# A change to a kernel

A Trainium2 kernel in raw Bass. Each change is traced through the code before it is run; then its result is given, and at the end why.

## The inputs

The reference program's inputs, by name, type and shape:

~~~text
x: float32 [16, 128, 256]
ctx_2048: float32 [16, 128, 256]
mask_Bx1xSxS_fk0: float32 [16, 1, 128, 128]
g_xattn: float32 [2]
g_ffn: float32 [2]
L0_xattn_theta_w: float32 [64, 128]
L0_xattn_theta_b: float32 [64]
L0_xattn_phi_w: float32 [64, 128]
L0_xattn_phi_b: float32 [64]
L0_xattn_g_w: float32 [64, 128]
L0_xattn_g_b: float32 [64]
L0_xattn_ln_gamma: float32 [64, 256]
L0_xattn_ln_beta: float32 [64, 256]
L0_xattn_out_w: float32 [128, 64]
L0_xattn_out_b: float32 [128]
L0_ffn_gate_w: float32 [64, 256]
L0_ffn_w_gate: float32 [64, 256, 176]
L0_ffn_w_up: float32 [64, 256, 176]
L0_ffn_w_down: float32 [64, 176, 256]
L0_ffn_sw_gate: float32 [256, 352]
L0_ffn_sw_up: float32 [256, 352]
L0_ffn_sw_down: float32 [352, 256]
L1_xattn_Wq: float32 [256, 256]
L1_xattn_Wk: float32 [256, 256]
L1_xattn_Wv: float32 [256, 256]
L1_xattn_Wo: float32 [256, 256]
L1_xattn_gate: float32 [1, 32, 1, 1]
L1_ffn_gate_weight: float32 [8, 256]
L1_ffn_w1: float32 [8, 256, 256]
L1_ffn_w2: float32 [8, 256, 256]
~~~

## The kernel

This version passes the check below. Parts that the changes do not touch are left out, as marked.

~~~python
import concourse.bass as bass
from concourse import mybir
from contextlib import ExitStack
import numpy as np
F32 = mybir.dt.float32
BF16 = mybir.dt.bfloat16
U32 = mybir.dt.uint32
I32 = mybir.dt.int32
ACT = mybir.ActivationFunctionType
ALU = mybir.AluOpType
AX = mybir.AxisListType
P = 128
B, S, H = 16, 128, 256
TOK = B * S
HC = H // P
LAT = 64
# ... lines 17 to 22 left out
NH, HD = 32, 8
# ... lines 24 to 26 left out
EPS = 1e-5
# ... lines 28 to 30 left out
W1 = 4
# ... lines 32 to 35 left out
    def one(self):
        self.n += 1
        return 1
# ... lines 39 to 41 left out
def rsqrt(nc, dve, done, count, y, v, half, t):
    vec = nc.vector
    vec.tensor_scalar(t.bitcast(I32), v.bitcast(I32), 1, None, ALU.arith_shift_right).then_inc(done, count.one())
    dve.wait_ge(done, count.n)
    vec.tensor_scalar(y.bitcast(I32), t.bitcast(I32), -1.0, float(RSQRT_MAGIC), ALU.mult, ALU.add).then_inc(done, count.one())
    dve.wait_ge(done, count.n)
    for _ in range(3):
        vec.scalar_tensor_tensor(t, y, -0.5, y, ALU.mult, ALU.mult).then_inc(done, count.one())
        dve.wait_ge(done, count.n)
        vec.tensor_tensor(half, t, v, ALU.mult).then_inc(done, count.one())
        dve.wait_ge(done, count.n)
        vec.scalar_tensor_tensor(y, half, 1.5, y, ALU.add, ALU.mult).then_inc(done, count.one())
        dve.wait_ge(done, count.n)
def build(nc, x, ctx, ctxT, mask, gates, theta_w, theta_b, phi_w, phi_b, g_w, g_b, gamma, beta, out_w, out_b,
# ... lines 56 to 60 left out
    with ExitStack() as whole:
# ... lines 62 to 65 left out
        pb = [whole.enter_context(nc.psum_tensor(f"bank{i}", [P, 512], F32)) for i in range(8)]
        X = sb("X", [P, B, H])
# ... lines 68 to 70 left out
        tanh_g = sb("tanh_g", [P, 4])
# ... lines 72 to 74 left out
        rs_t, rs_h = sb("rs_t", [P, W1]), sb("rs_h", [P, W1])
# ... lines 76 to 82 left out
        dve_done, pool_done = sem("dve_done"), sem("pool_done")
        one_ready = sem("one_ready")
        pe_passed, pool_passed = sem("pe_passed"), sem("pool_passed")
        consts_in, zero_made, zero_out = sem("consts_in"), sem("zero_made"), sem("zero_out")
        tanh_made, hgate_made, shared_in = sem("tanh_made"), sem("hgate_made"), sem("shared_in")
        def which_slots(nc, pool, count, p):
# ... lines 89 to 91 left out
            nc.gpsimd.tensor_scalar(iota_t[:, :], iota_t[:, :], float(P), None, ALU.add).then_inc(pool_done, count.one())
# ... lines 93 to 100 left out
        with ExitStack() as ph:
# ... lines 102 to 104 left out
            thw, phw, gw = (sb(n, [P, LAT], where=ph) for n in ("thw", "phw", "gw"))
            thb, phb = (sb(n, [LAT, 1], where=ph) for n in ("thb", "phb"))
            gb = sb("gb", [P, 2, LAT], where=ph)
            gam, bet = (sb(n, [LAT, H], where=ph) for n in ("gam", "bet"))
            ow, ob = sb("ow", [LAT, P], where=ph), sb("ob", [P, 1], where=ph)
            mean64 = sb("mean64", [LAT, LAT], where=ph)
# ... lines 111 to 115 left out
            wx = [sb(f"wx{p}", [P, H], where=ph) for p in range(2)]
            th = [sb(f"th{p}", [LAT, 2 * H], where=ph) for p in range(W1)]
            gx = [sb(f"gx{p}", [P, 2, LAT], where=ph) for p in range(W1)]
            pr = [sb(f"pr{p}", [P, 2, H], where=ph) for p in range(W1)]
            prT = [sb(f"prT{p}", [P, 2, H], where=ph) for p in range(W1)]
            hh = [sb(f"hh{p}", [LAT, H], where=ph) for p in range(W1)]
# ... lines 122 to 124 left out
            st = sb("st", [P, W1, 6], where=ph)
            mv = sb("mv", [P, W1, 2], where=ph)
            mvv = sb("mvv", [P, W1], where=ph)
            rstd = sb("rstd", [P, W1], where=ph)
            st2 = sb("st2", [LAT, W1, 2], where=ph)
            nmax = sb("nmax", [P, W1, 2], where=ph)
            psm = sb("psm", [P, W1, 2], where=ph)
            rin = sb("rin", [P, W1, 2], where=ph)
            t8 = sb("t8", [P, W1, 8], where=ph)
            i8 = sb("i8", [P, W1, 8], U32, where=ph)
            i8f = sb("i8f", [P, W1, 8], where=ph)
            ex = sb("ex", [P, W1, E1], where=ph)
            eq = sb("eq", [P, 2, K1, E1], where=ph)
            mf = sb("mf", [P, 2, E1], where=ph)
            mb = sb("mb", [P, W1, E1], BF16, where=ph)
# ... lines 140 to 146 stand in the diff
            s = {n: sem(n) for n in names}
            row_out = [sem(f"row_out{p}") for p in range(W1)]
            bank_a = [pb[2 * p] for p in range(W1)]
            bank_b = [pb[2 * p + 1] for p in range(W1)]
            NIT = B // W1
            with nc.Block() as block:
                @block.sync
                def _(sp):
                    def load_batches(it):
                        sp.dma_start(X[:, bass.ds(it * W1, W1), :], x[:, bass.ds(it * W1, W1), :]).then_inc(s["x_in"], 16)
                        sp.dma_start(CX[:, bass.ds(it * W1, W1), :], ctx[:, bass.ds(it * W1, W1), :]).then_inc(s["x_in"], 16)
                    load_batches(0)
                    for dst, src in ((phw, phi_w), (thw, theta_w), (gw, g_w), (thb, theta_b), (phb, phi_b), (idn, ident),
                                     (gam, gamma), (bet, beta), (ow, out_w), (ob, out_b), (upr, upper)):
                        sp.dma_start(dst[:, :], src).then_inc(consts_in, 16)
                    sp.dma_start(gb[:, :, :], g_b.rearrange("(a c l) -> a c l", a=1, c=1).to_broadcast([P, 2, LAT])).then_inc(consts_in, 16)
                    sp.dma_start(tanh_g[:, :], gates.rearrange("(a n) -> a n", a=1).to_broadcast([P, 4])).then_inc(consts_in, 16)
# ... lines 164 to 169 left out
                    def store_rows(it):
                        for p in range(W1):
                            sp.wait_ge(s["row_ready"], it * W1 + p + 1)
                            sp.dma_start(rows1[bass.ds((it * W1 + p) * P, P), :], row[:, p, :]).then_inc(row_out[p], 16)
# ... lines 174 to 193 left out
                def _(pool):
# ... lines 195 to 197 left out
                    pool.wait_ge(pool_done, did.n)
                    gp.iota(iota_c[:, :], [[1, CAP1]], base=0, channel_multiplier=0, allow_small_or_imprecise_dtypes=True).then_inc(pool_done, did.one())
                    pool.wait_ge(pool_done, did.n)
                    gp.iota(iota_t[:, :], [[1, P]], base=0, channel_multiplier=0, allow_small_or_imprecise_dtypes=True).then_inc(pool_done, did.one())
                    pool.wait_ge(pool_done, did.n)
                    gp.memset(mean64[:, :], 1.0 / LAT).then_inc(pool_done, did.one())
                    pool.wait_ge(pool_done, did.n)
                    gp.memset(ones_b[:, :], 1.0).then_inc(pool_done, did.one())
                    pool.wait_ge(pool_done, did.n)
                    pool.sem_inc(zero_made, 1)
                    pool.sem_inc(pool_done, -did.restart())
                @block.scalar
                def _(act):
# ... lines 211 to 216 stand in the diff
                            sc.activation(th[p][:, 0:H], bank_a[p][0:LAT, 0:H], ACT.Identity, bias=phb[:, 0:1])
                            sc.activation(th[p][:, H:2 * H], bank_a[p][0:LAT, H:2 * H], ACT.Identity, bias=thb[:, 0:1]).then_inc(s["pt_sb"], 1)
                        for p in range(W1):
                            act.wait_ge(s["nm_ready"], it * W1 + p + 1)
                            for c in range(2):
# ... lines 222 to 227 stand in the diff
                        for p in range(W1):
                            act.wait_ge(s["hn_ready"], it * W1 + p + 1)
                            sc.activation(hh[p][:, :], hh[p][:, :], ACT.Relu).then_inc(s["h_ready"], 1)
                        for p in range(W1):
                            act.wait_ge(s["xt_ready"], it * W1 + p + 1)
                            sc.activation(xT[p][:, :, :], bank_a[p][:, 0:H], ACT.Copy).then_inc(s["xT_sb"], 1)
                        for p in range(W1):
                            act.wait_ge(s["lnm_ready"], it * W1 + p + 1)
                            sc.activation(ex[:, p, :], bank_b[p][:, 448:512], ACT.Exp, bias=nmax[:, p, 0:1],
                                          accum_out=psm[:, p, 0:1]).then_inc(s["e_ready"], 1)
                        for p in range(W1):
                            act.wait_ge(s["gu_ready"], it * W1 + p + 1)
                            sc.activation(sg[p][:, 0:2, :], bank_a[p][:, 0:256], ACT.Silu)
                            sc.activation(sg[p][0:96, 2, :], bank_a[p][0:96, 256:384], ACT.Silu).then_inc(s["sg_ready"], 1)
# ... lines 242 to 253 stand in the diff
                    dve.wait_ge(dve_done, did.n)
                    v.memset(before[:, 0, :], 0.0).then_inc(dve_done, did.one())
                    dve.wait_ge(dve_done, did.n)
                    for _ in range(W1):
                        dve.sem_inc(s["banks_free"], 1)
                    dve.wait_ge(zero_made, 2)
                    dve.wait_ge(dve_done, did.n)
                    dve.sem_inc(dve_done, -did.restart())
# ... lines 262 to 270 stand in the diff
                    def slots_of(it, p):
                        v.tensor_tensor(G[p][:, :, :], cumc[:, p, :].unsqueeze(2).to_broadcast([P, E1, CAP1]),
                                        iota_c[:, :].unsqueeze(1).to_broadcast([P, E1, CAP1]), ALU.is_le).then_inc(s["G_ready"], 1)
                    def add_slots(it, p):
# ... lines 275 to 311 stand in the diff
                        v.scalar_tensor_tensor(mvv[0:LAT, :], mv[0:LAT, :, 1], EPS, mvv[0:LAT, :], ALU.add, ALU.subtract).then_inc(dve_done, did.one())
                        dve.wait_ge(dve_done, did.n)
                        rsqrt(nc, dve, dve_done, did, rstd[0:LAT, :], mvv[0:LAT, :], rs_h[0:LAT, :], rs_t[0:LAT, :])
                        for p in range(W1):
                            v.scalar_tensor_tensor(hh[p][:, :], bank_a[p][0:LAT, 0:H], mv[0:LAT, p, 0:1], gam[:, :], ALU.subtract, ALU.mult).then_inc(dve_done, did.one())
                            if p:
                                v.scalar_tensor_tensor(hh[p - 1][:, :], hh[p - 1][:, :], rstd[0:LAT, p - 1:p], bet[:, :], ALU.mult, ALU.add).then_inc(s["hn_ready"], 1)
                            dve.wait_ge(dve_done, did.n)
# ... lines 320 to 333 stand in the diff
                                                    ALU.subtract, ALU.mult).then_inc(s["xn2_ready"], 1)
                        for p in range(W1):
                            dve.wait_ge(s["lg_ready"], it * W1 + p + 1)
                            v.tensor_reduce(nmax[:, p, 0:1], bank_b[p][:, 448:512], axis=AX.X, op=ALU.max, negate=True).then_inc(s["lnm_ready"], 1)
                        for p in range(0, W1, 2):
                            two = slice(p, p + 2)
                            dve.wait_ge(s["e_ready"], it * W1 + p + 2)
                            v.reciprocal(rin[:, two, 0], psm[:, two, 0]).then_inc(dve_done, did.one())
                            dve.wait_ge(dve_done, did.n)
                            v.tensor_tensor(ex[:, two, :], ex[:, two, :], rin[:, two, 0:1].to_broadcast([P, 2, E1]), ALU.mult).then_inc(dve_done, did.one())
                            dve.wait_ge(dve_done, did.n)
                            v.max(t8[:, p, :], ex[:, p, :]).then_inc(dve_done, did.one())
                            v.max(t8[:, p + 1, :], ex[:, p + 1, :]).then_inc(dve_done, did.one())
# ... lines 347 to 356 left out
                            v.tensor_reduce(mf[:, :, :], eq[:, :, :, :].rearrange("p q k e -> p q e k"), axis=AX.X, op=ALU.add).then_inc(dve_done, did.one())
# ... lines 358 to 360 left out
                            dve.wait_ge(dve_done, did.n)
                            for q in range(p, p + 2):
                                v.tensor_tensor(before[:, q + 1, :], before[:, q, :], mb[:, q, :], ALU.add).then_inc(dve_done, did.one())
                                dve.wait_ge(dve_done, did.n)
                            dve.sem_inc(s["mb_ready"], 2)
                            dve.sem_inc(s["row_ready"], 2)
                        for p in range(W1):
                            dve.wait_ge(s["sg_ready"], it * W1 + p + 1)
                            v.tensor_tensor(sg[p][:, 0:2, :], sg[p][:, 0:2, :], bank_b[p][:, 0:256].rearrange("p (c t) -> p c t", c=2), ALU.mult).then_inc(dve_done, did.one())
                            v.tensor_tensor(sg[p][0:96, 2, :], sg[p][0:96, 2, :], bank_b[p][0:96, 256:384], ALU.mult).then_inc(dve_done, did.one())
                            dve.wait_ge(dve_done, did.n)
                            dve.sem_inc(s["hs_ready"], 1)
# ... lines 373 to 378 stand in the diff
                            xb = X[:, bass.ds(it * W1 + p, 1), :].rearrange("p a h -> p (a h)")
                            v.scalar_tensor_tensor(xb, bank_a[p][:, 0:H], tanh_g[:, 2:3], xb, ALU.mult, ALU.add).then_inc(dve_done, did.one())
                            dve.wait_ge(dve_done, did.n)
# ... lines 382 to 387 stand in the diff
                    dve.wait_ge(dve_done, did.n)
                    dve.sem_inc(dve_done, -did.restart())
# ... lines 390 to 396 stand in the diff
                    dve.wait_ge(dve_done, did.n)
                    v.tensor_copy(idx1[:, :], idx1f[:, :]).then_inc(dve_done, did.one())
                    dve.wait_ge(dve_done, did.n)
                    dve.wait_ge(dve_done, did.n)
                    dve.sem_inc(dve_done, -did.restart())
                @block.tensor
                def _(pe):
                    t = nc.tensor
                    pe.wait_ge(consts_in, CONSTS1)
                    pe.wait_ge(zero_made, 2)
                    def slots(it, p):
                        pe.wait_ge(s["G_ready"], it * W1 + p + 1)
                        gf = G[p][:, :, :].rearrange("p e c -> p (e c)")
                        for j in range(SLOTS1 // P):
                            last = t.matmul(bank_b[p][:, 384 + j:385 + j], gf[:, j * P:(j + 1) * P], ones_b[:, 0:1], start=True, stop=True)
                        last.then_inc(s["ix_ready"], 1)
                    with pe.Fori(0, NIT) as it:
                        for p in range(W1):
                            pe.wait_ge(s["banks_free"], it * W1 + p + 1)
                            pe.wait_ge(s["xn_ready"], it * W1 + p + 1)
                            t.matmul(bank_a[p][0:LAT, 0:H], phw[:, :], xn[p][:, :], start=True, stop=True)
                            t.matmul(bank_a[p][0:LAT, H:2 * H], thw[:, :], CX[:, bass.ds(it * W1 + p, 1), :].rearrange("p a h -> p (a h)"),
                                     start=True, stop=True).then_inc(s["pt_ready"], 1)
                            for c in range(2):
                                last = t.matmul(bank_b[p][:, c * LAT:(c + 1) * LAT], xn[p][:, c * P:(c + 1) * P], gw[:, :], start=True, stop=True)
                            last.then_inc(s["gxp_ready"], 1)
                        for p in range(W1):
                            pe.wait_ge(s["pt_sb"], it * W1 + p + 1)
                            for c in range(2):
                                last = t.matmul(bank_a[p][:, c * H:(c + 1) * H], th[p][:, H + c * P:H + (c + 1) * P], th[p][:, 0:H], start=True, stop=True)
                            last.then_inc(s["sc_ready"], 1)
                        for p in range(W1):
                            slots(it, p)
                        for p in range(W1):
                            pe.wait_ge(s["gx_sb"], it * W1 + p + 1)
                            pe.wait_ge(s["pn_ready"], it * W1 + p + 1)
                            for c in range(2):
                                for tc in range(2):
                                    last = t.transpose(bank_b[p][:, c * H + tc * P:c * H + (tc + 1) * P], pr[p][:, tc, c * P:(c + 1) * P], idn[:, :])
                            last.then_inc(s["ptr_ready"], 1)
                        for p in range(W1):
                            pe.wait_ge(s["prT_sb"], it * W1 + p + 1)
# ... lines 439 to 448 stand in the diff
                        for p in range(W1):
                            pe.wait_ge(s["xn2_ready"], it * W1 + p + 1)
                            for c in range(HC):
                                last = t.transpose(bank_a[p][:, c * P:(c + 1) * P], row[:, p, c * P:(c + 1) * P], idn[:, :])
                            last.then_inc(s["xt_ready"], 1)
                        pe.wait_ge(shared_in, 16 * 4)
                        for p in range(W1):
                            pe.wait_ge(s["xT_sb"], it * W1 + p + 1)
                            for c in range(HC):
                                last = t.matmul(bank_b[p][:, 448:512], xT[p][:, c, :], g1w[:, c, :], start=c == 0, stop=c == HC - 1)
                            last.then_inc(s["lg_ready"], 1)
                        for k, banks in enumerate((bank_a, bank_b)):
# ... lines 461 to 469 left out
                        for p in range(W1):
                            pe.wait_ge(s["hs_ready"], it * W1 + p + 1)
                            pe.wait_ge(s["mb_ready"], it * W1 + p + 1)
                            t.matmul(bank_b[p][:, 448:512], upr[:, :], mb[:, p, :], start=True, stop=False)
                            t.matmul(bank_b[p][:, 448:512], ones_b[:, :], before[:, p, :], start=False, stop=True).then_inc(s["cum_ready"], 1)
                            for j, (o, m) in enumerate(ISC):
                                last = t.matmul(bank_a[p][:, 0:H], sg[p][0:m, j, :], sdn[0:m, j, :], start=j == 0, stop=j == 2)
# ... lines 477 to 480 left out
        with ExitStack() as ph:
# ... lines 482 to 500 left out
            with nc.Block() as block:
                @block.sync
                def _(sp):
                    sp.dma_start(qrt[:, :], quarter).then_inc(consts_in, 16)
                    with sp.Fori(1, NIT) as it:
                        for r in range(R2):
                            sp.wait_ge(s["ug_ready"], (it - 1) * R2 + r + 1)
                            sp.dma_start(wgu_sb[r][:, :, :, :], w_gu[:, bass.ds((it * R2 + r) * 4, 4), :, :]).then_inc(experts_in[r], 16)
                            sp.wait_ge(s["y_ready"], (it - 1) * R2 + r + 1)
                            sp.dma_start(wd_sb[r][:, :, :, :], w_d[:, bass.ds((it * R2 + r) * 4, 4), :, :]).then_inc(down_in[r], 16)
                @block.gpsimd
                def _(pool):
# ... lines 513 to 515 left out
                    with pool.Fori(0, NIT) as it:
                        for r in range(R2):
                            pool.wait_ge(s["slots_free"], it * R2 + r + 1)
                            gp.tensor_copy(idxc[r][:, :], idx1[:, bass.ds(it * R2 + r, 1)]).then_inc(pool_done, did.one())
                            pool.wait_ge(pool_done, did.n)
                            pool.indirect_dma_start(xs[r][:, :], None, rows1, bass.IndirectOffsetOnAxis(ap=idxc[r][:, :], axis=0),
# ... lines 522 to 529 left out
                def _(act):
                    sc = nc.scalar
                    def rows(n, q):
                        act.wait_ge(s["st_ready"], n)
                        sc.activation(xsT[q][:, :, :], pb[q][:, 0:H], ACT.Copy).then_inc(s["xsT_sb"], 1)
                    def gates(n, q):
                        act.wait_ge(s["ug_ready"], n)
                        sc.activation(hm[q][:, :], pb[2 + q][:, 0:I1], ACT.Silu).then_inc(s["silu_ready"], 1)
                    def step(it, r, has1, has2):
# ... lines 539 to 542 left out
                        sc.activation(hT[q][:, :, :], pb[4 + q][0:I1H, 0:2 * P], ACT.Copy).then_inc(s["hT_sb"], 1)
# ... lines 544 to 550 left out
                def _(dve):
# ... lines 552 to 555 left out
                    def hidden(j, r, loads):
                        q = r % 2
                        dve.wait_ge(slots_in[r], loads)
                        v.tensor_tensor(w4[:, q, :], xs[r][:, bass.ds(H + j * 4, 4)], qrt[:, :], ALU.mult).then_inc(dve_done, did.one())
                        dve.wait_ge(dve_done, did.n)
                        v.tensor_reduce(ws[:, q:q + 1], w4[:, q, :], axis=AX.X, op=ALU.add).then_inc(dve_done, did.one())
# ... lines 562 to 565 left out
                    def step(it, r, has1, has2):
# ... lines 567 to 573 left out
                        part = [parts[:, bass.ds(j, 1), k, :].rearrange("p a h -> p (a h)") for k in range(3)]
# ... lines 575 to 633 left out
        with ExitStack() as ph:
# ... lines 635 to 652 left out
            pr = [sb(f"pc{i}", [P, 4, P], where=ph) for i in range(3)] + [sb("pc3", [P, 4, P], where=ph)]
# ... lines 654 to 663 left out
            st = sb("stc", [P, 2, 6], where=ph)
            mv = sb("mvc", [P, 2, 2], where=ph)
            mvv, rstd = sb("mvvc", [P, 2], where=ph), sb("rstdc", [P, 2], where=ph)
# ... lines 667 to 673 left out
            names = ["comb_ready", "comb_taken", "xc_ready", "xcT_ready", "xcT_sb", "qk_ready", "qk_sb", "ka_ready",
# ... lines 675 to 678 left out
                     "sc_ready", "nm_ready", "p_ready", "tr_ready", "evac_main", "evac_ad", "pv_done",
# ... lines 680 to 692 left out
            with nc.Block() as block:
                @block.sync
                def _(sp):
                    for dst, src in ((wq, wqkv), (wo_sb, wo), (g2w, gate2_w)):
                        sp.dma_start(dst[:, :, :], src).then_inc(consts_in, 16)
                    for dst, src in ((cosv, cos), (sinv, sin), (grp, group)):
                        sp.dma_start(dst[:, :], src).then_inc(consts_in, 16)
# ... lines 700 to 702 left out
                    def load(b, p):
                        sp.wait_ge(s["cin_free"], b + 1)
                        sp.dma_start(cT[p][:, :, :], ctxT[bass.ds(b, 1), :, :, :].rearrange("a p c t -> p (a c) t")).then_inc(ctx_in[p], 16)
                        sp.dma_start(mk[p][:, :], mask[bass.ds(b, 1), :, :].rearrange("a p k -> p (a k)")).then_inc(ctx_in[p], 16)
# ... lines 707 to 726 left out
                def _(pool):
# ... lines 728 to 739 left out
                    def rope(b):
# ... lines 741 to 749 left out
                        gp.tensor_tensor(q4, q4, r4, ALU.add).then_inc(pool_done, did.one())
# ... lines 751 to 765 left out
                    def scatter(b, p):
                        pool.wait_ge(s["sl_ready"], b + 1)
                        pool.sem_inc(pool_passed, 1)
                        pool.indirect_dma_start(rows2, bass.IndirectOffsetOnAxis(ap=sl[p][:, :], axis=0), xn4[p][:, :], None,
# ... lines 770 to 802 left out
                def _(act):
                    sc = nc.scalar
                    act.wait_ge(consts_in, CONSTS3)
                    sc.activation(hg[:, :], hg[:, :], ACT.Tanh).then_inc(hgate_made, 1)
                    act.wait_ge(s["buffers_made"], 1)
                    def hook(k, b, p, has1, end1, end2):
                        if end2 and k == 2:
                            act.wait_ge(s["x4T_ready"], b - 1)
                            sc.activation(x4T[:, :, :], mb_[:, 0:H], ACT.Copy).then_inc(s["x4T_sb"], 1)
                        if end2 and k == 5:
                            act.wait_ge(s["ln_ready"], b - 1)
                            sc.activation(e8[:, :], c8[:, :], ACT.Exp, bias=sm[:, 0:1], accum_out=sm[:, 1:2]).then_inc(s["e8_ready"], 1)
                        if k == 6 and (has1 or end2):
                            act.wait_ge(s["xcT_ready"], b + 2)
                            lo, hi = 0 if has1 else H, H + E2 if end2 else H
                            last = sc.activation(xT[:, lo:hi], mb_[:, lo:hi], ACT.Copy)
                            last.then_inc(s["xcT_sb"], 1)
                        if has1 and k == 7:
                            act.wait_ge(s["qk_ready"], b + 2)
                            sc.activation(qk[:, :, :, :], mb_[:, :], ACT.Copy).then_inc(s["qk_sb"], 1)
                        if has1 and k == 8:
                            act.wait_ge(s["ka_ready"], b + 2)
                            sc.activation(ak[:, :], mb_[:, 0:H], ACT.Copy)
                            sc.activation(vv[1 - p][1][:, :, 0:HD], mb_[:, H:2 * H].rearrange("p (h d) -> p h d", d=HD), ACT.Copy).then_inc(s["ka_sb"], 1)
                        if has1 and k == 9:
                            act.wait_ge(s["v_ready"], b + 2)
                            sc.activation(vv[1 - p][0][:, :, 0:HD], mb_[:, 0:H].rearrange("p (h d) -> p h d", d=HD), ACT.Copy)
                            sc.activation(kT[:, 1, :, :], mb_[:, H:2 * H], ACT.Copy).then_inc(s["v_sb"], 1)
                        if has1 and k == 10:
                            act.wait_ge(s["qkT_ready"], b + 2)
                            sc.activation(qT[1 - p][:, :, :], mb_[:, 0:H], ACT.Copy, scale=float(HD) ** -0.5)
                            sc.activation(kT[:, 0, :, :], mb_[:, H:2 * H], ACT.Copy).then_inc(s["qkT_sb"], 1)
                        if end1 and k == 11:
                            act.wait_ge(s["aT_ready"], b)
                            sc.activation(atT[:, :, :], mb_[:, 0:H], ACT.Copy).then_inc(s["aT_sb"], 1)
                    def evacuate(b, w):
                        if w < NM:
                            act.wait_ge(s["tr_ready"], b * U + w + 1)
                            sc.activation(prT[w % 2][:, :, :], trp[:, :], ACT.Copy).then_inc(s["evac_main"], 1)
                    def outputs(b, w):
                        act.wait_ge(s["ot_ready"], b * 4 + w // 4 + 1)
                        sc.activation(ots[w // 4 % 2][:, :, :], otb[w // 4 % 2][:, :], ACT.Copy).then_inc(s["ot_sb"], 1)
                    def turn(b, p, has1, end1, end2, first=False):
                        for u in range(U):
# ... lines 847 to 854 left out
                            for h in range(4):
                                last = sc.activation(pr[u % 4][:, h, :], score[u % 4][:, h * P:(h + 1) * P], ACT.Exp, bias=nm[:, u % 4, h:h + 1])
                            last.then_inc(s["p_ready"], 1)
# ... lines 858 to 875 left out
                def _(dve):
# ... lines 877 to 882 left out
                    def batch(b):
                        return X[:, bass.ds(b, 1), :].rearrange("p a h -> p (a h)")
                    def normalise(i, a, done, count, dst, src):
                        dve.wait_ge(done, count.n)
                        y, w, t, half = rstd[:, a:a + 1], mvv[:, a:a + 1], rs_t[:, a:a + 1], rs_h[:, a:a + 1]
                        if i == 0:
                            v.bn_stats(st[:, a, :], src).then_inc(done, count.one())
                        if i == 1:
                            v.bn_aggr(mv[:, a, :], st[:, a, :]).then_inc(done, count.one())
                        if i == 2:
                            v.tensor_scalar(w, mv[:, a, 1:2], EPS, None, ALU.add).then_inc(done, count.one())
                        if i == 3:
                            v.tensor_scalar(t.bitcast(I32), w.bitcast(I32), 1, None, ALU.arith_shift_right).then_inc(done, count.one())
                        if i == 4:
                            v.tensor_scalar(y.bitcast(I32), t.bitcast(I32), -1.0, float(RSQRT_MAGIC), ALU.mult, ALU.add).then_inc(done, count.one())
# ... lines 898 to 901 left out
                        if i in (7, 10, 13):
                            v.scalar_tensor_tensor(y, half, 1.5, y, ALU.add, ALU.mult).then_inc(done, count.one())
                        if i == 14:
                            v.tensor_scalar(dst, src, mv[:, a, 0:1], y, ALU.subtract, ALU.mult).then_inc(done, count.one())
                    def combined(b, slot):
                        if slot == 4:
                            dve.wait_ge(s["comb_ready"], b + 1)
                            v.scalar_tensor_tensor(batch(b), mb_[:, 0:H], tanh_g[:, 2:3], batch(b), ALU.mult, ALU.add).then_inc(s["norm_done"], norm.one())
# ... lines 910 to 921 left out
                    def attended(b, slot):
                        if slot == 18:
                            dve.wait_ge(s["o_taken"], b * 4 + 4)
                            v.reciprocal(rr[:, :, :], oa[:, :, :, HD]).then_inc(s["att_done"], att.one())
# ... lines 926 to 932 left out
                        if slot == 25:
                            dve.wait_ge(s["att_done"], att.n)
                            v.tensor_tensor(at[:, :, :], at[:, :, :], at2[:, :, :], ALU.add).then_inc(s["att_done"], att.one())
                            dve.wait_ge(s["att_done"], att.n)
                            dve.sem_inc(s["at_ready"], 1)
                    def projected(b, slot):
                        if slot == 40:
                            dve.wait_ge(s["wo_ready"], b + 1)
                            v.scalar_tensor_tensor(batch(b), mb_[:, 0:H], tanh_g[:, 1:2], batch(b), ALU.mult, ALU.add).then_inc(s["end_done"], end.one())
# ... lines 942 to 945 left out
                    def routed(b, p, slot):
# ... lines 947 to 973 left out
                        if slot == 18:
                            dve.wait_ge(s["e8_ready"], b + 1)
                            v.reciprocal(sm[:, 3:4], sm[:, 1:2]).then_inc(s["end_done"], end.one())
# ... lines 977 to 979 left out
                        if slot == 21:
                            dve.wait_ge(s["xcT_sb"], b + 4)
                            v.tensor_tensor(n8[:, :], xT[:, H:H + E2], m8[:, :], ALU.mult).then_inc(s["end_done"], end.one())
                            v.tensor_tensor(before2[:, :], before2[:, :], m8b[:, :], ALU.add).then_inc(s["end_done"], end.one())
                        if slot == 23:
                            dve.wait_ge(s["end_done"], end.n)
                            v.tensor_reduce(sm[:, 4:5], pe8[:, :], axis=AX.X, op=ALU.add).then_inc(s["end_done"], end.one())
                            v.tensor_reduce(sm[:, 5:6], n8[:, :], axis=AX.X, op=ALU.add).then_inc(s["end_done"], end.one())
                        if slot == 24:
                            dve.wait_ge(s["end_done"], end.n)
                            v.tensor_scalar(sm[:, 6:7], sm[:, 5:6], float(CAP2), None, ALU.is_le).then_inc(s["end_done"], end.one())
                            v.scalar_tensor_tensor(sm[:, 8:9], sm[:, 2:3], float(CAP2), sm[:, 5:6], ALU.mult, ALU.add).then_inc(s["end_done"], end.one())
                        if slot == 26:
                            dve.wait_ge(s["end_done"], end.n)
                            v.tensor_tensor(wt2[:, bass.ds(b, 1)], sm[:, 4:5], sm[:, 6:7], ALU.mult).then_inc(s["end_done"], end.one())
                            v.tensor_scalar(sm[:, 7:8], sm[:, 6:7], -SKIP, SKIP - 1.0, ALU.mult, ALU.add).then_inc(s["end_done"], end.one())
                        if slot == 27:
                            dve.wait_ge(s["end_done"], end.n)
                            v.tensor_tensor(sm[:, 8:9], sm[:, 8:9], sm[:, 7:8], ALU.add).then_inc(s["end_done"], end.one())
                        if slot == 28:
                            dve.wait_ge(s["end_done"], end.n)
                            v.tensor_copy(sl[p][:, :], sm[:, 8:9]).then_inc(s["end_done"], end.one())
                            v.tensor_scalar(slot_g[:, bass.ds(b, 1)], sm[:, 8:9], float(SLOTS2), None, ALU.min).then_inc(s["end_done"], end.one())
# ... lines 1003 to 1022 left out
                    def turn(b, p, loads, has1, end1, end2, first=False):
                        dve.wait_ge(dve_done, did.n)
                        for u in range(U):
                            dve.wait_ge(s["sc_ready"], b * U + u + 1)
                            sp4 = score[u % 4][:, :].rearrange("p (h t) -> p h t", h=4)
                            if u < NM:
                                v.tensor_tensor(sp4, sp4, mk[p][:, :].unsqueeze(1).to_broadcast([P, 4, P]), ALU.add).then_inc(dve_done, did.one())
                                small(3 * u, b, p, loads, has1, end1, end2)
                                dve.wait_ge(dve_done, did.n)
                            if u >= 4 or not first:
                                dve.wait_ge(s["p_ready"], b * U + u - 3)
                            v.tensor_reduce(nm[:, u % 4, :], sp4, axis=AX.X, op=ALU.max, negate=True).then_inc(s["nm_ready"], 1)
# ... lines 1035 to 1077 left out
                def _(pe):
# ... lines 1079 to 1087 left out
                    def hook(k, b, p, loads, has1, has2, end1, end2):
# ... lines 1089 to 1130 left out
                        if has1 and k == 10:
                            pe.wait_ge(s["v_sb"], b + 2)
                            pe.wait_ge(s["rope_ready"], b + 2)
                            for a in range(2):
                                for c in range(HC):
                                    src = qk[:, a, c * (NH // 2):(c + 1) * (NH // 2), :].rearrange("p h d -> p (h d)")
                                    last = t.transpose(mb_[:, a * H + c * P:a * H + (c + 1) * P], src, idn[:, :])
# ... lines 1138 to 1160 left out
                    def transposes(b, w, first=False):
                        pe.wait_ge(s["p_ready"], b * U + w + 1)
# ... lines 1163 to 1168 left out
                        for h in range(4):
                            last = t.transpose(trp[:, h * P:(h + 1) * P], pr[w % 4][:, h, :], idn[:, :])
# ... lines 1171 to 1188 left out
                    def turn(b, p, loads, spread, has1, has2, end1, end2, first=False):
                        pe.wait_ge(kd_in[p], spread)
                        for u in range(U):
                            if u >= 4 or not first:
                                pe.wait_ge(s["p_ready"], b * U + u - 3)
# ... lines 1194 to 1233 left out
        NY = 8
        with ExitStack() as ph:
# ... lines 1236 to 1248 left out
            with nc.Block() as block:
                @block.sync
                def _(sp):
                    with sp.Fori(0, E2 // 2 - 1) as it:
                        for q in range(2):
                            e = it * 2 + q + 2
                            sp.wait_ge(s["h_ready"], it * 2 + q + 1)
                            sp.dma_start(w1s[q][:, :, :], w1[:, bass.ds(e, 1), :, :].rearrange("p a c n -> p (a c) n")).then_inc(w1_in[q], 16)
                            sp.wait_ge(s["y_ready"], it * 2 + q + 1)
                            sp.dma_start(w2s[q][:, :, :], w2[:, bass.ds(e, 1), :, :].rearrange("p a c n -> p (a c) n")).then_inc(w2_in[q], 16)
                @block.scalar
                def _(act):
                    sc = nc.scalar
                    for q in range(2):
                        act.sem_inc(y_out[q], 32)
                    with act.Fori(0, E2 // 2) as it:
                        for q in range(2):
                            n = it * 2 + q + 1
                            act.wait_ge(s["h_ready"], n)
                            for m in range(HC):
                                last = sc.activation(mid[q][:, m, :], pb[2 + 2 * q + m][:, 0:CAP2], ACT.Gelu)
                            last.then_inc(s["h_sb"], 1)
                            act.wait_ge(s["y_sb"], n + 1)
                            act.dma_start(youts[bass.ds((it * 2 + q) * CAP2, 2 * P), :].rearrange("(c p) n -> p c n", p=P), ye[q][:, 0:2, :]).then_inc(y_out[q], 16)
                            act.dma_start(youts[bass.ds((it * 2 + q) * CAP2 + 2 * P, 64), :], ye[q][0:64, 2, :]).then_inc(y_out[q], 16)
                    with act.Fori(0, B // 2) as it:
                        act.wait_ge(s["res_ready"], it * 2 + 2)
                        act.dma_start(out[:, bass.ds(it * 2, 2), :], X[:, bass.ds(it * 2, 2), :]).then_inc(res_out, 16)
                    act.wait_ge(res_out, 16 * (B // 2))
                @block.gpsimd
                def _(pool):
                    gp, did = nc.gpsimd, Count()
                    def load_rows(e, q):
                        pool.dma_start(xe[q][:, 0:2, :], rows2[bass.ds(e * CAP2, 2 * P), :].rearrange("(c p) n -> p c n", p=P)).then_inc(rows_in[q], 16)
                        pool.dma_start(xe[q][0:64, 2, :], rows2[bass.ds(e * CAP2 + 2 * P, 64), :]).then_inc(rows_in[q], 16)
# ... lines 1284 to 1292 left out
                    with pool.Fori(0, B // NY) as it:
                        for q in range(NY):
                            pool.wait_ge(s["yg_free"], it * NY + q + 1)
                            gp.tensor_copy(sgc[q][:, :], slot_g[:, bass.ds(it * NY + q, 1)]).then_inc(pool_done, did.one())
                            pool.wait_ge(pool_done, did.n)
                            pool.indirect_dma_start(yg[q][:, :], None, youts, bass.IndirectOffsetOnAxis(ap=sgc[q][:, :], axis=0),
# ... lines 1299 to 1302 left out
                def _(dve):
# ... lines 1304 to 1307 left out
                    v.tensor_scalar(wt2g[:, :], wt2[:, :], tanh_g[:, 3:4], None, ALU.mult).then_inc(dve_done, did.one())
# ... lines 1309 to 1328 left out
                    with dve.Fori(0, B // NY) as it:
                        for q in range(NY):
                            dve.wait_ge(yg_in[q], it * 16 + 16)
                            xb = X[:, bass.ds(it * NY + q, 1), :].rearrange("p a h -> p (a h)")
                            v.scalar_tensor_tensor(xb, yg[q][:, :], wt2g[:, bass.ds(it * NY + q, 1)], xb, ALU.mult, ALU.add).then_inc(s["res_ready"], 1)
# ... lines 1334 to 1422 left out
~~~

## The check

Each version is built for the chip and then run in the instruction-level simulator with its race detector on. The run must end, and the outputs must be finite and agree with the reference within bounds. A version can fail by a data race, a semaphore race, a deadlock, NaN or inf, wrong values, a read of memory that it has not written, or a refusal by the build. The simulator fills memory that was never written with NaN and refuses most reads of bytes that still belong to an earlier tile.

## Change 1, to the kernel above

~~~diff
--- before.py
+++ after.py
@@ -140,7 +140,7 @@
             before = sb("before", [P, W1 + 1, E1], BF16, where=ph)
             cumc = sb("cumc", [P, W1, E1], BF16, where=ph)
             names = ["x_in", "xn_ready", "pt_ready", "gxp_ready", "pt_sb", "gx_sb", "sc_ready", "nm_ready",
-                     "p_ready", "pn_ready", "ptr_ready", "prT_sb", "tx_ready", "st2_ready", "mu_ready",
+                     "p_ready", "rin_ready", "pn_ready", "ptr_ready", "prT_sb", "tx_ready", "st2_ready", "mu_ready",
                      "hn_ready", "h_ready", "w_ready", "xn2_ready", "xt_ready", "xT_sb", "lg_ready", "gu_ready",
                      "lnm_ready", "e_ready", "mb_ready", "cum_ready", "G_ready", "ix_ready", "sg_ready",
                      "hs_ready", "dn_ready", "banks_free", "row_ready"]
@@ -211,6 +211,11 @@
                     sc = nc.scalar
                     act.wait_ge(consts_in, CONSTS1)
                     sc.activation(tanh_g[:, :], tanh_g[:, :], ACT.Tanh).then_inc(tanh_made, 1)
+                    def over_sum(it, p):
+                        act.wait_ge(s["rin_ready"], it * W1 + p + 1)
+                        for c in range(2):
+                            last = sc.activation(pr[p][:, c, :], pr[p][:, c, :], ACT.Copy, scale=rin[:, p, c:c + 1])
+                        last.then_inc(s["pn_ready"], 1)
                     with act.Fori(0, NIT) as it:
                         for p in range(W1):
                             act.wait_ge(s["pt_ready"], it * W1 + p + 1)
@@ -222,6 +227,9 @@
                                 last = sc.activation(pr[p][:, c, :], bank_a[p][:, c * H:(c + 1) * H], ACT.Exp,
                                                      bias=nmax[:, p, c:c + 1], accum_out=psm[:, p, c:c + 1])
                             last.then_inc(s["p_ready"], 1)
+                            if p:
+                                over_sum(it, p - 1)
+                        over_sum(it, W1 - 1)
                         for p in range(W1):
                             act.wait_ge(s["ptr_ready"], it * W1 + p + 1)
                             sc.activation(prT[p][:, :, :], bank_b[p][:, :], ACT.Copy).then_inc(s["prT_sb"], 1)
@@ -242,12 +250,14 @@
                 @block.vector
                 def _(dve):
                     v, did = nc.vector, Count()
-                    def norm_stats(src, p):
-                        v.bn_stats(st[:, p, :], src).then_inc(dve_done, did.one())
-                        dve.wait_ge(dve_done, did.n)
-                        v.bn_aggr(mv[:, p, :], st[:, p, :]).then_inc(dve_done, did.one())
-                        dve.wait_ge(dve_done, did.n)
-                        v.tensor_scalar(mvv[:, p:p + 1], mv[:, p, 1:2], EPS, None, ALU.add).then_inc(dve_done, did.one())
+                    def variances():
+                        dve.wait_ge(dve_done, did.n)
+                        for p in range(W1):
+                            v.bn_aggr(mv[:, p, :], st[:, p, :]).then_inc(dve_done, did.one())
+                        dve.wait_ge(dve_done, did.n)
+                        v.tensor_scalar(mvv[:, :], mv[:, :, 1], EPS, None, ALU.add).then_inc(dve_done, did.one())
+                        dve.wait_ge(dve_done, did.n)
+                        rsqrt(nc, dve, dve_done, did, rstd[:, :], mvv[:, :], rs_h[:, :], rs_t[:, :])
                     v.memset(idx1f[:, :], 0.0).then_inc(dve_done, did.one())
                     dve.wait_ge(dve_done, did.n)
                     v.memset(cumc[:, :, :], 2.0 * CAP1).then_inc(dve_done, did.one())
@@ -262,9 +272,8 @@
                     def norm_x(it):
                         dve.wait_ge(s["x_in"], it * 32 + 32)
                         for p in range(W1):
-                            norm_stats(X[:, bass.ds(it * W1 + p, 1), :], p)
-                        dve.wait_ge(dve_done, did.n)
-                        rsqrt(nc, dve, dve_done, did, rstd[:, :], mvv[:, :], rs_h[:, :], rs_t[:, :])
+                            v.bn_stats(st[:, p, :], X[:, bass.ds(it * W1 + p, 1), :]).then_inc(dve_done, did.one())
+                        variances()
                         for p in range(W1):
                             v.tensor_scalar(xn[p][:, :], X[:, bass.ds(it * W1 + p, 1), :], mv[:, p, 0:1], rstd[:, p:p + 1],
                                             ALU.subtract, ALU.mult).then_inc(s["xn_ready"], 1)
@@ -275,37 +284,36 @@
                         dve.wait_ge(s["ix_ready"], it * W1 + p + 1)
                         dve.wait_ge(dve_done, did.n)
                         v.tensor_tensor(idx1f[:, :], idx1f[:, :], bank_b[p][:, 384:400], ALU.add).then_inc(dve_done, did.one())
+                    def gated(it, p):
+                        xb = X[:, bass.ds(it * W1 + p, 1), :].rearrange("p a h -> p (a h)")
+                        v.scalar_tensor_tensor(xb, wx[p % 2][:, :], tanh_g[:, 0:1], xb, ALU.mult, ALU.add).then_inc(dve_done, did.one())
                     def step(it, more):
                         for p in range(W1):
                             dve.wait_ge(s["gxp_ready"], it * W1 + p + 1)
                             v.tensor_tensor(gx[p][:, :, :], bank_b[p][:, 0:2 * LAT].rearrange("p (c l) -> p c l", c=2), gb[:, :, :], ALU.add).then_inc(s["gx_sb"], 1)
-                            slots_of(it, p)
+                            if p >= 2:
+                                slots_of(it, p)
                         for p in range(W1):
                             dve.wait_ge(s["sc_ready"], it * W1 + p + 1)
                             v.tensor_reduce(nmax[:, p, :], bank_a[p][:, :].rearrange("p (c t) -> p c t", c=2), axis=AX.X, op=ALU.max, negate=True).then_inc(s["nm_ready"], 1)
                             add_slots(it, p)
                         for p in range(W1):
                             dve.wait_ge(s["p_ready"], it * W1 + p + 1)
-                            v.reciprocal(rin[:, p, :], psm[:, p, :]).then_inc(dve_done, did.one())
-                            dve.wait_ge(dve_done, did.n)
-                            for c in range(2):
-                                v.tensor_scalar(pr[p][:, c, :], pr[p][:, c, :], rin[:, p, c:c + 1], None, ALU.mult).then_inc(dve_done, did.one())
-                            dve.wait_ge(dve_done, did.n)
-                            dve.sem_inc(s["pn_ready"], 1)
+                            v.reciprocal(rin[:, p, :], psm[:, p, :]).then_inc(s["rin_ready"], 1)
                         if more:
                             norm_x(it + 1)
                         for p in range(W1):
                             dve.wait_ge(s["tx_ready"], it * W1 + p + 1)
                             v.bn_stats(st[0:LAT, p, :], bank_a[p][0:LAT, 0:H]).then_inc(dve_done, did.one())
-                            dve.wait_ge(dve_done, did.n)
+                        dve.wait_ge(dve_done, did.n)
+                        for p in range(W1):
                             v.bn_aggr(st2[:, p, :], st[0:LAT, p, :]).then_inc(dve_done, did.one())
-                            dve.wait_ge(dve_done, did.n)
-                            v.scalar_tensor_tensor(st2[:, p, 1:2], st2[:, p, 0:1], st2[:, p, 0:1], st2[:, p, 1:2], ALU.mult, ALU.add).then_inc(dve_done, did.one())
-                            dve.wait_ge(dve_done, did.n)
-                            dve.sem_inc(s["st2_ready"], 1)
-                        for p in range(W1):
-                            dve.wait_ge(s["mu_ready"], it * W1 + p + 1)
-                            v.tensor_copy(mv[0:LAT, p, :], bank_a[p][0:LAT, H:H + 2]).then_inc(dve_done, did.one())
+                        dve.wait_ge(dve_done, did.n)
+                        v.tensor_tensor(mvv[0:LAT, :], st2[:, :, 0], st2[:, :, 0], ALU.mult).then_inc(dve_done, did.one())
+                        dve.wait_ge(dve_done, did.n)
+                        v.tensor_tensor(st2[:, :, 1], mvv[0:LAT, :], st2[:, :, 1], ALU.add).then_inc(s["st2_ready"], 1)
+                        dve.wait_ge(s["mu_ready"], it + 1)
+                        v.tensor_copy(mv[0:LAT, :, :], bank_b[0][0:LAT, 0:2 * W1].rearrange("p (w t) -> p w t", t=2)).then_inc(dve_done, did.one())
                         dve.wait_ge(dve_done, did.n)
                         v.tensor_tensor(mvv[0:LAT, :], mv[0:LAT, :, 0], mv[0:LAT, :, 0], ALU.mult).then_inc(dve_done, did.one())
                         dve.wait_ge(dve_done, did.n)
@@ -320,14 +328,15 @@
                         v.scalar_tensor_tensor(hh[W1 - 1][:, :], hh[W1 - 1][:, :], rstd[0:LAT, W1 - 1:W1], bet[:, :], ALU.mult, ALU.add).then_inc(s["hn_ready"], 1)
                         for p in range(W1):
                             dve.wait_ge(s["w_ready"], it * W1 + p + 1)
-                            xb = X[:, bass.ds(it * W1 + p, 1), :]
                             v.scalar_tensor_tensor(wx[p % 2][:, :], bank_b[p][:, 0:H], ob[:, 0:1], CX[:, bass.ds(it * W1 + p, 1), :].rearrange("p a h -> p (a h)"), ALU.add, ALU.add).then_inc(dve_done, did.one())
+                            if p:
+                                gated(it, p - 1)
                             dve.wait_ge(dve_done, did.n)
-                            v.scalar_tensor_tensor(xb.rearrange("p a h -> p (a h)"), wx[p % 2][:, :], tanh_g[:, 0:1], xb.rearrange("p a h -> p (a h)"), ALU.mult, ALU.add).then_inc(dve_done, did.one())
-                            dve.wait_ge(dve_done, did.n)
-                            norm_stats(xb, p)
-                        dve.wait_ge(dve_done, did.n)
-                        rsqrt(nc, dve, dve_done, did, rstd[:, :], mvv[:, :], rs_h[:, :], rs_t[:, :])
+                        gated(it, W1 - 1)
+                        dve.wait_ge(dve_done, did.n)
+                        for p in range(W1):
+                            v.bn_stats(st[:, p, :], X[:, bass.ds(it * W1 + p, 1), :]).then_inc(dve_done, did.one())
+                        variances()
                         for p in range(W1):
                             dve.wait_ge(row_out[p], it * 16 + 16)
                             v.tensor_scalar(row[:, p, 0:H], X[:, bass.ds(it * W1 + p, 1), :], mv[:, p, 0:1], rstd[:, p:p + 1],
@@ -373,6 +382,9 @@
                         for p in range(W1):
                             dve.wait_ge(s["cum_ready"], it * W1 + p + 1)
                             v.tensor_scalar(cumc[:, p, :], bank_b[p][:, 448:512], 2.0 * CAP1, None, ALU.min).then_inc(dve_done, did.one())
+                            if 1 <= p <= 2:
+                                dve.wait_ge(dve_done, did.n)
+                                slots_of(it + 1, p - 1)
                         v.tensor_copy(before[:, 0, :], before[:, W1, :]).then_inc(dve_done, did.one())
                         for p in range(W1):
                             dve.wait_ge(s["dn_ready"], it * W1 + p + 1)
@@ -382,6 +394,8 @@
                             dve.sem_inc(s["banks_free"], 1)
                         dve.wait_ge(dve_done, did.n)
                         dve.sem_inc(dve_done, -did.restart())
+                    for p in range(2):
+                        slots_of(0, p)
                     norm_x(0)
                     dve.wait_ge(tanh_made, 1)
                     dve.wait_ge(consts_in, CONSTS1)
@@ -390,7 +404,7 @@
                     with dve.Fori(0, NIT - 1) as it:
                         step(it, True)
                     step(NIT - 1, False)
-                    for p in range(W1):
+                    for p in range(2, W1):
                         slots_of(NIT, p)
                     for p in range(W1):
                         add_slots(NIT, p)
@@ -439,10 +453,9 @@
                             for c in range(2):
                                 last = t.matmul(bank_a[p][0:LAT, 0:H], gx[p][:, c, :], prT[p][:, c, :], start=c == 0, stop=c == 1)
                             last.then_inc(s["tx_ready"], 1)
-                        for p in range(W1):
-                            pe.wait_ge(s["st2_ready"], it * W1 + p + 1)
-                            pe.sem_inc(pe_passed, 1)
-                            t.matmul(bank_a[p][0:LAT, H:H + 2], mean64[:, :], st2[:, p, :], start=True, stop=True).then_inc(s["mu_ready"], 1)
+                        pe.wait_ge(s["st2_ready"], it + 1)
+                        pe.sem_inc(pe_passed, 1)
+                        t.matmul(bank_b[0][0:LAT, 0:2 * W1], mean64[:, :], st2[:, :, :].rearrange("p w t -> p (w t)"), start=True, stop=True).then_inc(s["mu_ready"], 1)
                         for p in range(W1):
                             pe.wait_ge(s["h_ready"], it * W1 + p + 1)
                             t.matmul(bank_b[p][:, 0:H], ow[:, :], hh[p][:, :], start=True, stop=True).then_inc(s["w_ready"], 1)
~~~

### Trace

1. The hunks in order.
   - Names: adds semaphore `rin_ready`.
   - ACT: `over_sum` scales `pr[p]` in place by `rin` and increments `pn_ready`. It is called one behind the Exp.
   - DVE `variances` replaces `norm_stats` and touches `st`, `mv`, `mvv`, `rstd`.
   - `norm_x`: all `bn_stats` first, then `variances()`.
   - `step`: `slots_of(it, p)` only for p >= 2; `reciprocal` increments `rin_ready`; `st2` work is batched with one `st2_ready`; `mu` is read from `bank_b[0][0:LAT, 0:8]`.
   - `gated` is pipelined over `wx[p % 2]`.
   - The cum loop issues `slots_of(it + 1, 0)` and `(it + 1, 1)`. The prologue issues `slots_of(0, 0..1)`, the epilogue only p = 2, 3.
   - PE: one mean matmul into `bank_b[0]`, and `pe_passed` once per trip.

2. `over_sum`, order of data. ACT writes `pr[p]` by Exp, with `p_ready` on c = 1. DVE waits `p_ready >= it*4+p+1`, and the reciprocal increments `rin_ready`, for which ACT waits. The ScalarE queue is strict FIFO, and the increment fires at completion, so both Exps of p are finished when the Copy reads `pr[p]`. PE reads `pr[p]` after `pn_ready`, now on the c = 1 Copy. Next trip's Exp into `pr[p]` comes after ACT's own `ptr_ready` wait. Closed.

3. Can `over_sum` deadlock? At p = 1 ACT waits for `rin_ready` 1. DVE reaches that reciprocal after four `nm_ready` and four `add_slots`. These need `sc_ready` and `ix_ready`, which depend on `pt_sb` (all four issued by ACT earlier) and `G_ready`, not on any `p_ready`. No cycle.

4. `rin` and `psm` reuse. The later `v.reciprocal(rin[:, two, 0], ...)` overwrites `rin` in the same trip. Before it DVE has waited for `tx_ready`, which follows `prT_sb`, `ptr_ready` and `pn_ready`, so the ACT read is over. The gate Exp rewrites `psm[:, p, 0:1]` after ACT waited for `rin_ready`. The operand `scale=rin[:, p, c:c+1]` is a [128,1] fp32 pointer; the Trainium skill's ScalarE page allows scale as an immediate or such a pointer. Closed.

5. Did `pn_ready` also guard `bank_b[p]`? The transposes overwrite columns 0:512, including 384:400 that `add_slots` reads. All four `add_slots` precede the first reciprocal on DVE, a strict FIFO queue, and `rin_ready` fires on that later instruction. The order survives through DVE to ACT to PE.

6. `variances`. The wait on `dve_done` covers `bn_stats`; four `bn_aggr` are followed by a wait, then `mvv[:, :]` [128,4] from `mv[:, :, 1]` [128,4], a wait, then `rsqrt`. Readers of the old `mv` and `rstd` are earlier DVE instructions. Closed.

7. Batched `st2`. After the waited `bn_aggr`, `mvv[0:LAT]` gets mean squared, is waited for, and is added to `st2[:, :, 1]` [64,4] with `st2_ready`. PE waits `it + 1`: values 1, 2, 3, 4 over four trips, one increment each. `mu_ready` likewise. The operand is [64, 8], the output [64, 8], and the copy reads it as [64, 4, 2]; columns 2p and 2p+1 belong to p. Next trip's `bn_aggr` comes after the `mu_ready` wait. Values match the old formula.

8. Is `bank_b[0]` free for the mean? ACT's `prT` read of it is over, since PE waited `prT_sb` for all p before `tx`. The next PE write there, `ow`, waits for `h_ready`, behind `hn_ready`, behind the waited `mv` copy. The start flag clears bits with no group open. Closed. A waiter on `pe_passed`, if any, is not printed and is not judged.

9. `gated`. Trip 0 writes `wx[0]`, waited. Trip 1 writes `wx[1]`, gates p = 0 from `wx[0]`, waited. Trip 2 rewrites `wx[0]` after that wait. Trip 3 gates p = 2, waits, then `gated(it, 3)` and a wait precede `bn_stats` of X. Closed.

10. `G` counts and data. Prologue: `G_ready` = 2, after `zero_made` and the `cumc` memset were waited for. Step 0: p = 2, 3 raise it to 4, the cum loop to 6. Middle trip it = 2: enters at 10, reaches 12 by p = 3, leaves at 14. Last trip leaves at 18, and the epilogue gives 20. `slots(it, p)` waits for it*4+p+1, the order produced. In the cum loop, p = 1 waits and then reads `cumc[0]`; p = 2 reads `cumc[1]`. The old `G[0]`, `G[1]` reads by PE ended before `ix_ready`, which DVE waited for. Data is sound.

11. Did `G_ready` carry another order? Before, `slots_of(it, p)` followed the `gx[p]` add on DVE:
    `v.tensor_tensor(gx[p]..., bank_b[p][:, 0:2 * LAT]...)`.
    So PE, after `G_ready >= it*4+p+1`, could write `bank_b[p][:, 384 + j:385 + j]` only when that PSUM read was complete. Now, for p = 0 and 1, `G_ready` has its value before the trip begins: at it = 0 it is 2 while PE needs 1 and 2; at it = 1 it is 6 while PE needs 5 and 6.

12. Does another wait order them? PE between `gxp_ready` and `slots(it, 0)` waits for `banks_free` and `xn_ready` (raised by DVE before these `gx` adds), and `pt_sb` (ACT, after `pt_ready`, no DVE read involved). `gx_sb` is waited for only afterwards, before the transposes. So no path leads from the DVE read of `bank_b[0]` to the PE write of `bank_b[0]`, and the same holds for `bank_b[1]`. For p = 2 and 3 the old order remains, since `slots_of` follows `gx[p]`.

13. Are they the same memory? Columns 0:128 and 384:400 are disjoint bytes, but one 2 KiB bank and all four quadrants. The Trainium skill's PSUM page says a TensorE write and a VectorE read in one bank and quadrant collide even on disjoint columns, and asks for guards by bank. In time the pair is usually apart: PE still has projections, an ACT round trip and eight score matmuls to go, while DVE needs one short add. A checker that looks only at real overlap or bytes could miss it; one that demands order per bank reports it.

14. Post-loop `slots(NIT, 0..1)`: `slots_of(NIT, p)` follows the waited `cumc[p]` read of `bank_b[p]`, so that side is ordered. The missing order is confined to steps 11 to 13.

15. Weighing: counts, values, shapes and progress all close. The remaining fault is the unordered DVE read and PE write in `bank_b[0]` and `bank_b[1]`, first met in trip 0. It is certain as missing order and unlikely as overlap in time. The forecast is a data race of the PSUM bank kind, with a real chance of passing if the bank check goes by time or by bytes.

Verdict before the run: it fails with a data race (chance of passing: 42 in 100).

### Result

The version failed with a data race.

~~~text
PsumBankConflict: PSUM bank conflict (core 0): PE WRITE(bank1) and the earlier DVE READ(bank1) both use PSUM bank 1, partitions 0-31, and nothing orders them: the earlier instruction is DVE instruction #30 and engine PE is only synchronized with DVE instructions through #29.
Prior Instruction I-384 : DVE TensorTensor wait:S[gxp_ready]>=R[DVE_tmp_381] out=[dt.float32@gx0_set:[[128, 128], [1, 128]]] in=[dt.float32@bank1_set:[[512, 128], [1, 128]], dt.float32@gb_set:[[128, 128], [1, 128]]] op=AluOpType.add  update:S[gx_sb]++1
Current Instruction I-1139 :  PE Matmult wait:S[G_ready]>=R[PE_tmp_1070] out=[dt.float32@bank1_set+384:[[512, 128], [1, 1]]] in=[dt.bfloat16@ones_b_set:[[128, 128], [1, 1]], dt.bfloat16@shared_set+8192:[[12288, 128], [1, 128]]] start_tensor_calc=True stop_tensor_calc=True tile_size=(128, 128) tile_position=(0, 0) 
~~~

## Trying a fix

Steps 11 to 13 found it: `bank1` is `bank_b[0]`, DVE #30 (I-384) is the `gx[0]` add, I-1139 the `slots` matmul at column 384. PE must wait for `gx_sb` before each in-loop `slots`; inside `slots`, the call with NIT would wait forever.

~~~diff
--- before.py
+++ after.py
@@ -441,4 +441,5 @@
                             last.then_inc(s["sc_ready"], 1)
                         for p in range(W1):
+                            pe.wait_ge(s["gx_sb"], it * W1 + p + 1)
                             slots(it, p)
                         for p in range(W1):
~~~

The `gx[p]` add itself increments `gx_sb`, so the new wait orders its PSUM read before the matmul, for p = 0 and 1 alike. The count is the one PE already waits for before the transposes. DVE reaches the adds on `gxp_ready`, without needing any `slots` of the same trip, so no cycle arises. The remaining risk is a second fault hidden behind this one, for instance a left-out waiter on `pe_passed`, now raised once per trip. Chance of passing: 85 in 100.

The patched version passed the check.

The run confirms the order that the new wait supplies; the patched version was not run on a chip. It cures the fault and keeps the whole change. Given up is only the freedom of PE to start `slots` for p = 0 and 1 before the add. The wait adds no order for p = 2 and 3, and the later `gx_sb` wait is now redundant. The remark on the call with NIT rests on left-out PE lines.

## Why change 1 failed

The deciding rule is in the Trainium skill's PSUM page: two engines on one bank and quadrant need an order, even on disjoint columns. Before change 1, `slots_of(it, p)` followed the `gx[p]` add on DVE for every p, so the wait for `G_ready` also told PE that the bank read was over.

On a chip, an overlap in time would raise `PSUM_COLLISION` and could corrupt the read. The eight score matmuls and ACT's projections in between make overlap unlikely, but nothing excludes it (not run).

The trace in hindsight. The forecast before the first run was right. Step 11 decided it, step 12 excluded the other waits, and step 13 applied the bank rule. Recounted, `G_ready` goes 2, 6, 10, 14, 18, then 20, as step 10 has it.

The result settles the doubt of steps 13 and 15: the ground that the message gives is missing order in bank 1, partitions 0-31, not shared bytes or overlap in time. Step 10's "Data is sound" rested partly on left-out lines, since the message shows the `G` operand inside `shared_set`, whose layout is not printed. The pass of the patched version raises no objection there, nor to the `pe_passed` count that step 8 left unjudged.

To carry over. When an instruction that raises a semaphore is moved ahead of a PSUM access on its engine, check whether that semaphore also told another engine that the access was complete. If it did, see that some wait still orders that access before the other engine's next access to the same bank and quadrant, even at other columns.
